# A change to a kernel

A Trainium2 kernel in raw Bass. Each change is traced through the code before it is run; then its result is given, and at the end why.

## The inputs

From the reference program:

~~~python
kernel_name = 'mk_gnn_ffn_d1_gnn_r8_162dd4'
~~~

The reference program's inputs, by name, type and shape:

~~~text
x: float32 [1250, 768]
src: int32 [21250]
dst: int32 [21250]
L0_gnn_W1: float32 [768, 2048]
L0_gnn_att_src1: float32 [4, 512]
L0_gnn_att_dst1: float32 [4, 512]
L0_gnn_b1: float32 [2048]
L0_gnn_W2: float32 [2048, 768]
L0_gnn_att_src2: float32 [1, 768]
L0_gnn_att_dst2: float32 [1, 768]
L0_gnn_b2: float32 [768]
L0_ffn_Wr: float32 [768, 8]
L0_ffn_w1: float32 [8, 768, 384]
L0_ffn_w3: float32 [8, 768, 384]
L0_ffn_w2: float32 [8, 384, 768]
L0_ffn_s1: float32 [768, 384]
L0_ffn_s3: float32 [768, 384]
L0_ffn_s2: float32 [384, 768]
~~~

## The kernel

This version passes the check below. Parts that the changes do not touch are left out, as marked.

~~~python
from contextlib import ExitStack
import numpy as np
import concourse.bass as bass
from concourse import mybir
ALU = mybir.AluOpType
ACT = mybir.ActivationFunctionType
AX = mybir.AxisListType
F32 = mybir.dt.float32
F16 = mybir.dt.float16
BF16 = mybir.dt.bfloat16
I32 = mybir.dt.int32
U32 = mybir.dt.uint32
# ... lines 13 to 18 left out
def build(nc, x, src, dst, W1, as1, ad1, b1, W2, as2, ad2, b2, Wr, w1, w3, w2, s1, s3, s2, out):
    N, D = x.shape
    NE = src.shape[0]
    H, C = as1.shape
# ... lines 23 to 25 left out
    KD = D // 128
# ... lines 27 to 42 left out
    NB = len(DB)
# ... lines 44 to 90 left out
    XTR = at(o, [128, 3, 2, KD, T], F16); o += 9024
    W1S = at(o, [128, KD, 2, C], F16); o += 12288
# ... lines 93 to 106 left out
    W1F = at(o_ct, [128, KD, C], F32)
# ... lines 108 to 125 left out
    X2T = at(o_e, [128, 2, KD, N], F16)
# ... lines 127 to 141 left out
    XGT = [at(o_e + b * 9408, [128, 2, KD, SLOTS], F16) for b in range(2)]
# ... lines 143 to 182 left out
    WRS = small([128, KD, 2, E], F16)
    WRG = small([128, KD, E], F32)
# ... lines 185 to 215 left out
    XTD = dram("xt_d", [NT, 128, 2 * KD * T], F16)
# ... lines 217 to 223 left out
    with ctx:
# ... lines 225 to 298 left out
        s_y2 = sem("y_exp")
        s_y3 = sem("y_elu")
        s_y5 = sem("h1_hi")
        s_y6 = sem("h1_lo")
        s_h1s = [sem(f"h1_stored{b}") for b in range(2)]
        s_a2 = sem("al2_part_done")
        s_a2r = sem("al2_rows_kept_then_scaled")
        s_a2c = sem("al2_columns_done")
        s_vs = sem("v2_split")
        s_w2g = [sem(f"w2_in_slot{b}") for b in range(3)]
        s_w2h = sem("w2_hi")
        s_w2l = sem("w2_lo")
        s_ht = [sem(f"h1_loaded{b}") for b in range(4)]
        s_pj2 = sem("projection2_done")
        s_h2h = sem("h2_hi")
        s_h2l = sem("h2_lo")
        s_xr = [sem(f"x_residual_loaded{j}") for j in range(NT)]
        s_xb = sem("x_plus_bias")
        s_at2 = sem("attention2_done")
        s_x2 = sem("x2_made")
        s_xn2 = sem("x2_normalised")
        s_xns = [sem(f"xn2_stored{b}") for b in range(2)]
        s_x2t = sem("x2_transposed")
        s_x2h = sem("x2T_hi")
        s_x2lo = sem("x2T_lo")
        s_wrl = sem("router_loaded")
        s_lg = sem("logits_done")
        s_lgm = sem("logits_shifted")
        s_pe = sem("probs_exp")
        s_wg = [sem(f"ffn_weights_loaded{q}") for q in range(3)]
        s_wgh = sem("ffn_weights_hi")
        s_wgl = sem("ffn_weights_lo")
        s_gdn = sem("gate_done")
        s_udn = sem("up_done")
        s_sg = sem("silu_made")
        s_gx = sem("gate_times_up")
        s_ah = sem("act_hi")
        s_alo = sem("act_lo")
        s_s3 = sem("scores_split")
        s_s3t = sem("scores_transposed")
        s_s3c = sem("scores_rows_made")
        s_sd3 = sem("shared_down_done")
        s_sdc = sem("shared_copied")
        s_sdr = sem("shared_added")
        s_rr = sem("rank_rows_done")
        s_rk = sem("rank_rows_used")
        s_ind = sem("slots_onehot_made")
        s_tk = sem("token_table_done")
        s_tok = sem("token_table_made")
        s_xg = [sem(f"rows_gathered{b}") for b in range(XGN)]
        s_xgt = sem("rows_transposed")
        s_xgh = sem("rows_hi")
        s_xgl = sem("rows_lo")
        s_ed = sem("expert_down_done")
        s_yo = sem("expert_rows_made")
        s_tkf = sem("slot_numbers_made")
        s_wsl = sem("slot_weights_made")
        s_ysc = [sem(f"expert_rows_added_to_out{b}") for b in range(4)]
        s_fin = sem("x2_and_shared_stored")
        block = ctx.enter_context(nc.Block())
        def w1_use(h, k):
            return KD * (h - 1) + k
        def w1_in(h, k):
            if h == 0:
                return W1F[:, k, :], s_wst[0], 16
            u = w1_use(h, k)
            return WST[:, u % 2, 0:C], s_wst[u % 2], 16 * (u // 2 + 1 + (1 - u % 2))
        def step(h, b, i):
            return NT * (NB * h + b) + i
        def ht_use(j):
            return (HT[0], s_ht[0], 16) if j == 0 else (HT[1 + (j - 1) % 3], s_ht[1 + (j - 1) % 3], 16 * (1 + (j - 1) // 3))
        def x_tile(h, q):
            return (Q0 + q) % NT if h == 0 else q
        def x_use(h, q):
            return Q0 + NT * h + q
        def max_row(h):
            return ROWM[:, :] if 0 < h < H else ROW[:, 0, :]
        def bank2(j):
            return (0, 2, 6)[j % 3]
        def mask_use(h, j):
# ... lines 379 to 395 stand in the diff
                return range(g - NG + W2_EARLY, g - NG + W2_EARLY + 1)
            if h == H:
                return range(W2_EARLY, NCH)
            return range(0)
        HALF = 2304
        ROWS = (slice(0, 112), slice(112, T))
        def ffn_weights(n):
            if n == 0:
                return s1, s3, s2
            return w1[n - 1], w3[n - 1], w2[n - 1]
        @block.sync
        def _(sp):
            sp.dma_start(ED[:, 0], src.rearrange("(a q p) -> q a p", a=2, p=T)).then_inc(s_edges, 16)
            sp.dma_start(ED[:, 1], dst.rearrange("(a q p) -> q a p", a=2, p=T)).then_inc(s_edges, 16)
            for n, (a, b) in enumerate(PIECES):
                for r in ROWS:
                    sp.dma_start(XA[r, a:b, :], x[T * a:T * b, :].rearrange("(i p) d -> p i d", p=T)[r]
                                 ).then_inc(s_x[n], 16)
            sp.dma_start(W1F[:, :, :], W1[:, 0:C].rearrange("(k p) c -> p k c", p=128)).then_inc(s_wst[0], 16)
            with nc.allow_non_contiguous_dma(reason="one small column load"):
                sp.dma_start(b1c[:, :], b1.rearrange("(c p) -> p c", p=128)).then_inc(s_bias, 16)
            def load_w(u, view):
                sp.wait_ge(s_wl, KD + max(u - 1, 0))
                sp.dma_start(WST[:, u % 2, :], view).then_inc(s_wst[u % 2], 16)
            def load_al(h):
                if h:
                    sp.wait_ge(s_hl, NT * h)
                for r in ROWS:
                    n = r.stop - r.start
                    sp.dma_start(AR1[r, 0, :], as1[h:h + 1, :].to_broadcast([n, C])).then_inc(s_arep, 16)
                    sp.dma_start(AR1[r, 1, :], ad1[h:h + 1, :].to_broadcast([n, C])).then_inc(s_arep, 16)
            def load_w1_rows(h, ks):
                for k in ks:
                    load_w(w1_use(h, k), W1[128 * k:128 * k + 128, C * h:C * h + C])
            def store_xt(i):
                sp.wait_ge(s_xtl, i + 1)
                sp.dma_start(XTD[i], XTR[:, i % 3].rearrange("p a k n -> p (a k n)")).then_inc(s_xts[i % 3], 16)
            def slot_uses(v):
                return 16 * (v // 3 + 1)
            def load_xt(h, q):
                v = x_use(h, q)
                i = x_tile(h, q)
                if v - 3 < NT:
                    sp.wait_ge(s_xts[v % 3], slot_uses(v - 3))
                sp.wait_ge(s_proj, v - 3 - Q0 + 1)
                if h == 0:
                    sp.wait_ge(s_xts[i % 3], slot_uses(i))
                sp.dma_start(XTR[:, v % 3].rearrange("p a k n -> p (a k n)"), XTD[i]).then_inc(s_xts[v % 3], 16)
            def load_v2(ch):
                if ch >= 3:
                    sp.wait_ge(s_vp, 2 * (ch - 2))
                sp.dma_start(WV[ch % 3][:, :], W2[128 * ch:128 * ch + 128, :]).then_inc(s_w2g[ch % 3], 16)
            load_al(0)
            for i in range(NT):
                store_xt(i)
            sp.wait_ge(s_xT, NT)
            sp.dma_start(A2R[:, 0, :], as2.to_broadcast([128, D])).then_inc(s_a2v, 16)
            sp.dma_start(A2R[:, 1, :], ad2.to_broadcast([128, D])).then_inc(s_a2v, 16)
            for ch in range(3):
                load_v2(ch)
            for q in range(3, NT):
                load_xt(0, q)
            load_w1_rows(1, range(2))
            for ch in range(3, 8):
                load_v2(ch)
            load_al(1)
            def chain_row(h):
                sp.wait_ge(s_alc, h + 1)
                sp.dma_start(ALD[h], TR[0:NT, :]).then_inc(s_ald, 16)
                sp.wait_ge(s_ald, 16 * (h + 1))
                if h:
                    sp.wait_ge(s_mu, NT * h)
                if h == H:
                    sp.wait_ge(s_p1, NT * NB * H)
                    sp.wait_ge(s_p2, NT * NB * H)
                for r in ROWS:
                    sp.dma_start(max_row(h)[r, :], ALD[h:h + 1].rearrange("o a n -> o (a n)"
                                                                          ).to_broadcast([r.stop - r.start, N])
                                 ).then_inc(s_row, 16)
            def load_masks(h, t):
                u = (NT // 2) * (h - 1) + t
                if u < 2:
                    sp.wait_ge(s_mu, NT)
                else:
                    sp.wait_ge(s_mu, NT * (1 + (u - 2) // (NT // 2)) + 2 * ((u - 2) % (NT // 2)) + 2)
                for r in ROWS:
                    sp.dma_start(MSKL[u % 2][r, :, :],
                                 MSKD[2 * t:2 * t + 2].rearrange("j p n -> p j n")[r]).then_inc(s_ml[u % 2], 16)
            def chain_shift(h):
                sp.wait_ge(s_aac, h + 1)
                sp.dma_start(AAD[h], TR[:, :]).then_inc(s_aad, 16)
                sp.wait_ge(s_aad, 16 * (h + 1))
                if h:
                    sp.wait_ge(s_p1, NT * NB * h)
                    sp.wait_ge(s_p2, NT * NB * h)
                for r in ROWS:
                    sp.dma_start(ROW[r, :, :].rearrange("p a n -> p (a n)"),
                                 AAD[h:h + 1].rearrange("o a n -> o (a n)").to_broadcast([r.stop - r.start, 2 * N])
                                 ).then_inc(s_rows, 16)
            def store_h1(k):
                h, b = divmod(k, NB)
                j0, nj = TB[b].start, len(TB[b])
                sp.wait_ge(s_y6, CH * (k + 1))
                for part in range(2):
                    sp.dma_start(H1D[j0:j0 + nj, :, part, CH * h:CH * h + CH, :].rearrange("j p c n -> p j (c n)"),
                                 H1O[k % 2][:, part, 0:nj, :, :].rearrange("p j c n -> p j (c n)")
                                 ).then_inc(s_h1s[k % 2], 16)
            chain_row(0)
            load_w1_rows(1, range(2, KD))
            for i in range(3):
                load_xt(1, i)
            for ch in range(8, NCH):
                load_v2(ch)
            for j in range(NT):
                sp.wait_ge(s_mm, j + 1)
                for r in ROWS:
                    sp.dma_start(MSKD[j, r], MSK[r, j % 2, :]).then_inc(s_ms[j % 2], 16)
            for i in range(3, 6):
                load_xt(1, i)
            chain_shift(0)
            for i in range(6, NT):
                load_xt(1, i)
            for b in range(2):
                sp.wait_ge(s_ms[b], 32 * (NT // 2))
            def load_w2(ch):
                if ch == 0:
                    sp.wait_ge(s_mu, NT * H)
                if ch >= 3:
                    sp.wait_ge(s_w2l, ch - 2)
                u = NCH + ch
                sp.dma_start(W2G[u % 3][:, :], W2[128 * ch:128 * ch + 128, :]).then_inc(s_w2g[u % 3], 16)
            for h in range(H):
                if h + 1 < H:
                    if h:
                        store_h1(NB * h - 1)
                        for i in range(3, NT):
                            load_xt(h + 1, i)
                    else:
                        for t in range(2):
                            load_masks(1, t)
                    chain_row(h + 1)
                    load_masks(h + 1, 2)
                    if h + 2 < H:
                        load_al(h + 2)
                        load_w1_rows(h + 2, range(2))
                    load_masks(h + 1, 3)
                    load_masks(h + 1, 4)
                    if h + 2 < H:
                        load_w1_rows(h + 2, range(2, KD))
                    store_h1(NB * h)
                    chain_shift(h + 1)
                    if h + 2 < H:
                        for t in range(2):
                            load_masks(h + 2, t)
                    else:
                        sp.dma_start(WRG[:, :, :], Wr.rearrange("(k p) e -> p k e", p=128)).then_inc(s_wrl, 16)
                        for ch in range(3):
                            load_w2(ch)
                    if h + 2 < H:
                        for i in range(3):
                            load_xt(h + 2, i)
                    store_h1(NB * h + 1)
                else:
                    store_h1(NB * h - 1)
                    store_h1(NB * h)
                    for ch in range(3, 6):
                        load_w2(ch)
            def load_ht(j):
                place, arrived, value = ht_use(j)
                if j == 0:
                    sp.wait_ge(s_h1s[(NB * H - 3) % 2], 32 * ((NB * H - 3) // 2 + 1))
                    sp.wait_ge(s_h1s[(NB * H - 4) % 2], 32 * ((NB * H - 4) // 2 + 1))
                    sp.wait_ge(s_p6, NT * NB * H)
                elif j == 1:
                    sp.wait_ge(s_a2, NB * H - 1)
                    sp.wait_ge(s_h1s[(NB * H - 2) % 2], 32 * ((NB * H - 2) // 2 + 1))
                elif j == 2:
                    sp.wait_ge(s_a2, NB * H)
                    sp.wait_ge(s_h1s[(NB * H - 1) % 2], 32 * ((NB * H - 1) // 2 + 1))
                elif j >= 4:
                    sp.wait_ge(s_pj2, j - 2)
                sp.dma_start(place[:, :, :, :].rearrange("p a c n -> p (a c n)"),
                             H1D[j].rearrange("p a c n -> p (a c n)")).then_inc(arrived, 16)
            load_ht(0)
            for ch in range(6, 8):
                load_w2(ch)
            store_h1(NB * H - 2)
            for ch in range(8, 11):
                load_w2(ch)
            load_ht(1)
            load_w2(11)
            store_h1(NB * H - 1)
            for ch in range(12, NCH):
                load_w2(ch)
            load_ht(2)
            sp.wait_ge(s_w2l, NCH)
            for t in range(2):
                load_masks(H, t)
            chain_row(H)
            load_ht(3)
            for t in range(2, 5):
                load_masks(H, t)
            load_ht(4)
            chain_shift(H)
            for j in range(5, NT):
                load_ht(j)
            sp.wait_ge(s_pj2, NT)
            for r in ROWS:
                sp.dma_start(B2R[r, :], b2.rearrange("(o d) -> o d", o=1).to_broadcast([r.stop - r.start, D])
                             ).then_inc(s_bias, 16)
            for j in range(NT):
                for r in ROWS:
                    sp.dma_start(X2[r, j, :], x[T * j:T * j + T, :][r]).then_inc(s_xr[j], 16)
            sp.wait_ge(s_p4, NT * NB * (H + 1))
            def weight_part(n, q):
                w = ffn_weights(n)[q]
                place = WG0 if n == 0 and q < 2 else WG
                sp.dma_start(place[:, HALF * q:HALF * q + HALF].rearrange("p (k i) -> p k i", i=w.shape[1]),
                             w.rearrange("(k p) i -> p k i", p=128)).then_inc(s_wg[q], 16)
            weight_part(0, 0)
            weight_part(0, 1)
            def store_xn(i):
                sp.wait_ge(s_xn2, i + 1)
                for r in ROWS:
                    sp.dma_start(XND[T * i:T * i + T, :][r], XN2[r, i % 2, :]).then_inc(s_xns[i % 2], 16)
            for i in range(NT - 1):
                store_xn(i)
            sp.wait_ge(s_at2, NT)
            weight_part(0, 2)
            store_xn(NT - 1)
            def load_ffn(n):
                for q in range(3):
                    sp.wait_ge(s_wgh, 3 * (n - 1) + q + 1)
                    sp.wait_ge(s_wgl, 3 * (n - 1) + q + 1)
# ... lines 630 to 641 left out
        def _(pool):
# ... lines 643 to 681 left out
            for k in range(KD):
                w = w1_in(1, k)[0]
                pool.wait_ge(s_wh, KD + k + 1)
# ... lines 685 to 758 left out
        def _(act):
# ... lines 760 to 783 left out
            for i in range(NT):
# ... lines 785 to 792 left out
                if 4 <= i < 4 + KD:
# ... lines 794 to 800 left out
            w1_hi(1, range(KD))
# ... lines 802 to 883 left out
            for h in range(H):
# ... lines 885 to 893 left out
                for g in range(NG):
                    b, c = g // (CH + 1), g % (CH + 1) - 1
                    cur = CUR_STEPS[h][g]
# ... lines 897 to 899 left out
                    if h + 1 < H:
                        p_steps(h + 1, NEXT_STEPS[h][g] // 2)
# ... lines 902 to 904 left out
                    if h + 1 < H:
                        p_steps(h + 1, NEXT_STEPS[h][g] - NEXT_STEPS[h][g] // 2)
                    if h + 2 < H and g in W1_AT:
                        w1_hi(h + 2, (W1_AT[g],))
# ... lines 909 to 1011 left out
        def _(dve):
# ... lines 1013 to 1053 left out
            def w1_lo(h, ks):
                for k in ks:
                    dve.wait_ge(s_wh, KD * h + k + 1)
# ... lines 1057 to 1072 left out
            def xt_lo(i):
# ... lines 1074 to 1078 left out
                if 4 <= i < 4 + KD:
# ... lines 1080 to 1167 left out
            def p_leaky(h, b, i):
                q = step(h, b, i)
                lo, n = DB[b]
                dve.wait_ge(s_p1, q + 1)
                V.scalar_tensor_tensor(TMP[:, q % NTMP, 0:n], ROW[:, 0, lo:lo + n], AL[:, 0, h, i:i + 1],
                                       TMP[:, q % NTMP, 0:n], ALU.add, ALU.max).then_inc(s_p2, 1)
            def p_count(h, b, i):
                q = step(h, b, i)
                lo, n = DB[b]
                dve.wait_ge(s_p3, q + 1)
                V.scalar_tensor_tensor(TMP[:, q % NTMP, 0:n], TMP[:, q % NTMP, 0:n], 1.0, CT[:, i, lo:lo + n], ALU.min,
                                       ALU.mult).then_inc(s_p4, 1)
            def p_lo(h, b, i):
                q = step(h, b, i)
                lo, n = DB[b]
                dve.wait_ge(s_p5, q + 1)
                V.tensor_tensor(P[:, i, 1, lo:lo + n], TMP[:, q % NTMP, 0:n], P[:, i, 0, lo:lo + n], ALU.subtract
                                ).then_inc(s_p6, 1)
            p_made = [0] * (H + 1)
            def p_steps(h, n):
                for u in range(p_made[h], min(p_made[h] + n, NT * NB + 2)):
                    if u < NT * NB:
                        p_leaky(h, *divmod(u, NT))
                    if 1 <= u <= NT * NB:
                        p_count(h, *divmod(u - 1, NT))
                    if 2 <= u:
                        p_lo(h, *divmod(u - 2, NT))
                p_made[h] = min(p_made[h] + n, NT * NB + 2)
            for j in range(NT):
                chain_max(0, j)
                if j % 3 == 2:
                    h_lo(1, j // 3)
            chain_shift(0)
            chain_shift_rows(0)
            def den_read(h, b):
                a = NG * h + (CH + 1) * b
                n = DB[b][1]
                dve.wait_ge(s_att, a + 1)
                V.reciprocal(RDEN[:, 0:n], PS[:, a % 4, 0:n]).then_inc(s_rd, 1)
            def att_read(h, b, c):
                a = NG * h + (CH + 1) * b + c + 1
                y = CH * (NB * h + b) + c
                n = DB[b][1]
                if c == 0:
                    dve.wait_ge(s_rd, NB * h + b + 1)
                dve.wait_ge(s_att, a + 1)
                if y >= 3:
                    dve.wait_ge(s_y6, y - 2)
                V.tensor_tensor(YB[:, y % 3, 0:n], PS[:, a % 4, 0:n], RDEN[:, 0:n], ALU.mult).then_inc(s_y1, 1)
            def y_elu(h, b, c):
                y = CH * (NB * h + b) + c
                n = DB[b][1]
                dve.wait_ge(s_y2, y + 1)
                V.scalar_tensor_tensor(YB[:, y % 3, 0:n], YB[:, y % 3, 0:n], -1.0, RB[:, 0:n], ALU.add,
                                       ALU.min).then_inc(s_y3, 1)
            def h1_lo(h, b, c):
                k = NB * h + b
                y = CH * k + c
                n, nj = DB[b][1], len(TB[b])
                dve.wait_ge(s_y5, y + 1)
                V.scalar_tensor_tensor(H1O[k % 2][:, 1, 0:nj, c, :], YB[:, y % 3, 0:n].rearrange("p (j n) -> p j n", n=T),
                                       SX, H1O[k % 2][:, 0, 0:nj, c, :], ALU.mult, ALU.subtract).then_inc(s_y6, 1)
            def w2_lo(ch):
                dve.wait_ge(s_w2h, ch + 1)
                V.scalar_tensor_tensor(W2S[ch][:, 1, :], W2G[(NCH + ch) % 3][:, :], SW, W2S[ch][:, 0, :], ALU.mult,
                                       ALU.subtract).then_inc(s_w2l, 1)
            for h in range(H):
                if h + 1 < H:
                    for i in range(NT // 3 if h == 0 else 0, NT):
                        h_lo(h + 1, i)
                        p_steps(h, PJ_STEPS[h][i])
                else:
                    p_steps(h, 2)
                maxed = 0
                for g in range(NG):
                    b, c = g // (CH + 1), g % (CH + 1) - 1
                    cur = CUR_STEPS[h][g]
                    if c < 0:
                        den_read(h, b)
                    else:
# ... lines 1248 to 1254 stand in the diff
                    p_steps(h, cur // 2)
                    if h + 1 < H:
# ... lines 1257 to 1266 stand in the diff
                    if h + 1 < H:
                        p_steps(h + 1, NEXT_STEPS[h][g] - NEXT_STEPS[h][g] // 2)
                    if c >= 0:
                        h1_lo(h, b, c)
                    if h + 2 < H and g in W1_AT:
                        w1_lo(h + 2, (W1_AT[g],))
                    for ch in w2_at(h, g):
                        w2_lo(ch)
            for ch in w2_at(H, 0):
                w2_lo(ch)
            dve.wait_ge(s_a2, NB * H)
            V.tensor_copy(A2W[:, :], PS[0:12, 4, 0:500]).then_inc(s_a2r, 1)
            dve.wait_ge(s_a2c, 1)
            AC = PS[0:T, 5, 0:2 * NT].rearrange("p (j a) -> p a j", a=2)
            V.tensor_scalar(AL[:, :, H, :], AC, 1.0 / (SX * SW), None, ALU.mult).then_inc(s_a2r, 1)
            chain_row(H)
            def h2_lo(j):
                dve.wait_ge(s_h2h, j + 1)
                b = bank2(j)
                V.memset(H2[j][:, 0, D:D + 1], 1.0).then_inc(s_h2l, 1)
                V.memset(H2[j][:, 1, D:D + 1], 0.0).then_inc(s_h2l, 1)
                V.scalar_tensor_tensor(H2[j][:, 1, 0:D].rearrange("p (a n) -> p a n", a=2),
                                       PS[0:T, b:b + 2, 0:DH], 1.0 / SW,
                                       H2[j][:, 0, 0:D].rearrange("p (a n) -> p a n", a=2), ALU.mult,
                                       ALU.subtract).then_inc(s_h2l, 1)
            dve.wait_ge(s_wh, KD * H + 1)
            V.scalar_tensor_tensor(WRS[:, :, 1, :], WRG[:, :, :], SW, WRS[:, :, 0, :], ALU.mult, ALU.subtract
                                   ).then_inc(s_wl, 1)
            h2_lo(0)
            for j in range(NT):
                chain_max(H, j)
            chain_shift(H)
            h2_lo(1)
            chain_shift_rows(H)
            for j in range(2, NT):
                p_steps(H, P2_STEPS[j])
                h2_lo(j)
            def x2t_lo(i):
                dve.wait_ge(s_x2h, i + 1)
                b = 2 * (i % 2)
                V.tensor_tensor(X2T[:, 1, :, T * i:T * i + T].rearrange("p (a k) n -> p a k n", a=2),
                                PS[:, b:b + 2, 0:375].rearrange("p a (k n) -> p a k n", n=T),
                                X2T[:, 0, :, T * i:T * i + T].rearrange("p (a k) n -> p a k n", a=2),
                                ALU.subtract).then_inc(s_x2lo, 1)
            for j in range(NT):
                dve.wait_ge(s_at2, j + 1)
                b = 4 + 2 * (j % 2)
                link(V.reciprocal(ZZ[:, j:j + 1], PS[0:T, b + 1, DH - 1:DH]))
                link(V.tensor_scalar(ZZ[:, j:j + 1], ZZ[:, j:j + 1], 1.0 / SX, None, ALU.mult))
                dve.wait_ge(s_xb, j + 1)
                link(V.scalar_tensor_tensor(X2[:, j, 0:DH + 1], PS[0:T, b, 0:DH + 1], ZZ[:, j:j + 1],
                                            X2[:, j, 0:DH + 1], ALU.mult, ALU.add))
                V.scalar_tensor_tensor(X2[:, j, DH + 1:D], PS[0:T, b + 1, 0:DH - 1], ZZ[:, j:j + 1],
                                       X2[:, j, DH + 1:D], ALU.mult, ALU.add).then_inc(s_x2, 1)
                dve.wait_ge(s_x2, j + 1)
                norm(X2, BS, MV, (j,), len(PIECES) + 1 + j)
                if j >= 2:
                    dve.wait_ge(s_x2t, j - 1)
                    dve.wait_ge(s_xns[j % 2], 32 * (j // 2))
                V.tensor_scalar(XN2[:, j % 2, :], X2[:, j, :], MV[:, j, 0:1], SD[:, j:j + 1], ALU.subtract,
                                ALU.mult).then_inc(s_xn2, 1)
                if j:
                    x2t_lo(j - 1)
            def ffn_lo(n, q):
                dve.wait_ge(s_wgh, 3 * n + q + 1)
                V.scalar_tensor_tensor(WS[n % 2][:, 1, HALF * q:HALF * q + HALF],
                                       (WG0 if n == 0 and q < 2 else WG)[:, HALF * q:HALF * q + HALF], SW,
                                       WS[n % 2][:, 0, HALF * q:HALF * q + HALF], ALU.mult, ALU.subtract
                                       ).then_inc(s_wgl, 1)
            ffn_lo(0, 0)
            x2t_lo(NT - 1)
            ffn_lo(0, 1)
            ffn_lo(0, 2)
            dve.wait_ge(s_lg, 1)
            dve.wait_ge(s_const, 23 + KD)
            link(V.tensor_scalar(LG[:, :, :], PS[0:T, 5, 0:NT * E].rearrange("p (j e) -> p j e", e=E),
                                 1.0 / (SX * SW), None, ALU.mult))
            link(V.tensor_reduce(RK[:, 0, :], LG[:, :, :], AX.X, ALU.max))
            V.tensor_tensor(LG[:, :, :], LG[:, :, :], RK[:, 0, :].unsqueeze(2).to_broadcast([T, NT, E]),
                            ALU.subtract).then_inc(s_lgm, 1)
# ... lines 1347 to 1467 left out
        def _(pe):
# ... lines 1469 to 1480 left out
            def x_T(i):
# ... lines 1482 to 1485 left out
                for k in range(KD):
# ... lines 1487 to 1510 left out
            def proj(h, tiles=range(NT)):
                pe.wait_ge(s_wl, KD * (h + 1))
                for i in tiles:
# ... lines 1514 to 1520 left out
                    for k in range(KD):
                        ins = mm3(PS[0:T, 6 + i % 2, :], lambda a: XTR[:, v % 3, a, k, :],
                                  lambda b: W1S[:, k, b, :], k == 0, k == KD - 1)
# ... lines 1524 to 1537 left out
            counts(range(T0, ET))
            pe.wait_ge(s_cs, 1)
            M(PS[:, 7, 0:1], onesf[:, :], MX[:, 0:1], start=True, stop=True).then_inc(s_once, 1)
            pe.wait_ge(s_cs, 2)
            total = pe.value_load(flag[0:1, 0:1])
            with pe.If(total != TOTAL):
                with pe.Fori(0, NC) as c:
                    pe.wait_ge(s_gk, 2 * c)
                    M(PS[0:T, 5, 0:KC], OL[:, ET, :], iok[:, 0, :], start=True, stop=False)
                    with pe.Fori(0, ET // 2) as t:
                        for u in range(2):
                            pe.wait_ge(s_go, c * ET + 2 * t + u + 1)
                            M(PS[0:T, 5, 0:KC], OL[:, bass.ds(2 * t + u, 1), :], OR[:, u, 0, :], start=False,
                              stop=False).then_inc(s_gu, 1)
                    M(PS[0:T, 5, 0:KC], OL[:, ET, :], iok[:, 0, :], start=False, stop=True).then_inc(s_gd, 1)
            pe.wait_ge(s_ctok, 2)
            for j in range(NT):
                if j >= 3:
                    pe.wait_ge(s_mm, j - 2)
                b = 2 * (j % 3)
                for i in range(NT):
                    ins = nc.tensor.transpose(PH[0:T, col16(b, i):col16(b, i) + T], CT[:, i, T * j:T * j + T], idh[0:T, 0:T])
                ins.then_inc(s_mt, 1)
                if j % 3 == 2:
                    proj(1, (j // 3,))
            pe.wait_ge(s_hl, NT + 3)
            chain_shift(0)
            proj(1, range(NT // 3, NT))
            def att(h, b, c):
                a_ = NG * h + (CH + 1) * b + c + 1
                t = a_ % 4
                lo, n = DB[b]
                if a_ >= 4:
                    k0, c0 = divmod(a_ - 4, CH + 1)
                    if c0 == 0:
                        pe.wait_ge(s_rd, k0 + 1)
                    else:
                        pe.wait_ge(s_y1, CH * k0 + c0)
                else:
                    pe.wait_ge(s_mm, NT)
                for i in range(NT):
                    if c < 0:
                        pe.wait_ge(s_p6, step(h, b, i) + 1)
                        for part in range(2):
                            ins = M(PS[:, t, 0:n], ones[:, :], P[:, i, part, lo:lo + n],
                                    start=i == 0 and part == 0, stop=i == NT - 1 and part == 1)
                    else:
                        hb = HB[h % 2]
                        for pa, pb in ((0, 0), (0, 1), (1, 0)):
                            ins = M(PS[:, t, 0:n], hb[:, i, pa, 128 * c:128 * c + 128],
                                    P[:, i, pb, lo:lo + n], start=i == 0 and pa + pb == 0,
                                    stop=i == NT - 1 and pa == 1)
                        if c == CH - 1 and i < NT - 1:
                            ins.then_inc(s_pf, 1)
                ins.then_inc(s_att, 1)
            def al2(k):
                h, b = divmod(k, NB)
                n, nj = DB[b][1], len(TB[b])
                pe.wait_ge(s_y6, CH * (k + 1))
                if k == 0:
                    pe.wait_ge(s_vs, 1)
                for c in range(CH):
                    for part in range(2):
                        ins = M(PS[0:12, 4, 0:n], V2S[:, CH * h + c, 8 - 4 * b:20 - 4 * b],
                                H1O[k % 2][:, part, 0:nj, c, :], start=k + c + part == 0,
                                stop=k == NB * H - 1 and c == CH - 1 and part == 1)
                ins.then_inc(s_a2, 1)
            def al2_columns():
                pe.wait_ge(s_a2r, 1)
                for b in range(NB):
                    for j in TB[b]:
                        lo = T * (j - TB[b].start)
                        ins = M(PS[0:T, 5, 2 * j:2 * j + 2], A2W[:, lo:lo + T], SEL[:, b, :], start=True, stop=True)
                ins.then_inc(s_a2c, 1)
            for h in range(H):
                if h and h + 1 < H:
                    proj(h + 1)
                for g in range(NG):
                    b, c = g // (CH + 1), g % (CH + 1) - 1
                    if c == CH - 1 and NB * h + b:
# ... lines 1618 to 1624 stand in the diff
                ht, arrived, value = ht_use(j)
                pe.wait_ge(arrived, value)
                if j < 2:
                    pe.wait_ge(s_y1, CH * NB * H - 2 + 2 * j)
                if j >= 3:
                    pe.wait_ge(s_h2l, 3 * (j - 2))
                b = bank2(j)
                for ch in range(NCH):
                    if j == 0:
                        pe.wait_ge(s_w2l, ch + 1)
                        if ch == 4:
                            al2(NB * H - 1)
                    if j == 1:
                        if ch == 2:
                            al2_columns()
                        if ch == 6:
                            chain_row(H)
                    for q in range(2):
                        ins = mm3(PS[0:T, b + q, 0:DH], lambda a: ht[:, a, ch, :],
                                  lambda r: W2S[ch][:, r, DH * q:DH * q + DH], ch == 0, ch == NCH - 1)
                ins.then_inc(s_pj2, 1)
                if j == 2:
                    chain_shift(H)
            def x2_T(i):
                pe.wait_ge(s_xn2, i + 1)
                if i >= 2:
                    pe.wait_ge(s_x2lo, i - 1)
                b = 2 * (i % 2)
                for k in range(KD):
                    ins = nc.tensor.transpose(PS[:, b + k // 3, T * (k % 3):T * (k % 3) + T],
                                              XN2[:, i % 2, 128 * k:128 * k + 128], idf[0:T, 0:T])
                ins.then_inc(s_x2t, 1)
            pe.wait_ge(s_aac, H + 1)
            pe.wait_ge(s_h2l, 3 * (NT - 1))
            for j in range(NT):
                if j >= 2:
                    pe.wait_ge(s_x2, j - 1)
                b = 4 + 2 * (j % 2)
                for i in range(NT):
                    if j == 0:
                        pe.wait_ge(s_h2l, 3 * (i + 1))
                    for b_ in range(NB):
                        if j == TB[b_].start:
                            pe.wait_ge(s_p6, step(H, b_, i) + 1)
                    for q, (lo, n) in enumerate(((0, DH + 1), (DH + 1, DH))):
                        ins = mm3(PS[0:T, b + q, 0:n], lambda a: P[:, i, a, T * j:T * j + T],
                                  lambda r: H2[i][:, r, lo:lo + n], i == 0, i == NT - 1)
                ins.then_inc(s_at2, 1)
                if j:
                    x2_T(j - 1)
            def logits(j):
                for k in range(KD):
                    ins = mm3(PS[0:T, 5, E * j:E * j + E], lambda a: X2T[:, a, k, T * j:T * j + T],
                              lambda r: WRS[:, k, r, :], k == 0, k == KD - 1)
                return ins
            pe.wait_ge(s_wl, KD * H + 1)
            pe.wait_ge(s_x2, NT - 1)
            pe.wait_ge(s_x2lo, NT - 2)
            for j in range(NT - 2):
                logits(j)
            x2_T(NT - 1)
            pe.wait_ge(s_x2lo, NT)
            for j in range(NT - 2, NT):
                ins = logits(j)
            ins.then_inc(s_lg, 1)
            def gate_or_up(n, q, wb, rhs, w, m):
                if n:
                    pe.wait_ge((s_sg, s_gx)[q], n)
                for k in range(KD):
                    ins = mm3(PS[:, 6 + q, 0:w],
                              lambda a: wb[:, a, HALF * q + INNER * k + 128 * m:HALF * q + INNER * k + 128 * m + 128],
                              lambda r: rhs(r, k), k == 0, k == KD - 1)
                ins.then_inc((s_gdn, s_udn)[q], 1)
            def rank_rows(r):
                j, k = divmod(r, 2)
                t = 3 * (r % 2)
                if r >= 2:
                    pe.wait_ge(s_rk, r - 1)
                else:
                    pe.wait_ge(s_s3c, 3)
# ... lines 1705 to 1757 left out
            def rows_T(g):
# ... lines 1759 to 1765 left out
                for k in range(KD):
# ... lines 1767 to 1815 left out
~~~

## The check

Each version is built for the chip and then run in the instruction-level simulator with its race detector on. The run must end, and the outputs must be finite and agree with the reference within bounds. A version can fail by a data race, a semaphore race, a deadlock, NaN or inf, wrong values, a read of memory that it has not written, or a refusal by the build. The simulator fills memory that was never written with NaN and refuses most reads of bytes that still belong to an earlier tile.

## Change 1, to the kernel above

~~~diff
--- before.py
+++ after.py
@@ -379,17 +379,19 @@
             u = (NT // 2) * (h - 1) + j // 2
             return u % 2, 32 * (u // 2 + 1)
         PJ_STEPS = [[0, 0, 0, 0, 2, 2, 2, 2, 2, 2], [1] * NT, [1] * NT]
-        CUR_STEPS = [[3, 3, 2, 2, 2, 2, 2, 2, 2, 0, 0, 0, 0, 0, 0],
-                     [2, 2, 2, 2, 2, 2, 2, 0, 0, 0, 0, 0, 0, 0, 0],
-                     [2, 2, 2, 2, 2, 2, 2, 0, 0, 0, 0, 0, 0, 0, 0],
+        CUR_STEPS = [[3, 3, 3, 3, 3, 2, 2, 1, 0, 0, 0, 0, 0, 0, 0],
+                     [3, 3, 3, 3, 3, 2, 2, 1, 0, 0, 0, 0, 0, 0, 0],
+                     [3, 3, 2, 2, 2, 2, 2, 2, 2, 0, 0, 0, 0, 0, 0],
                      [3, 3, 3, 3, 2, 2, 2, 0, 0, 0, 0, 0, 0, 0, 0]]
-        MAX_STEPS = [0, 0, 2, 2, 2, 2, 2, 0, 0, 0, 0, 0, 0, 0, 0]
-        NEXT_STEPS = [[0, 0, 0, 0, 0, 0, 0, 0, 0, 0, 0, 2, 2, 2, 2],
-                      [0, 0, 0, 0, 0, 0, 0, 0, 0, 0, 0, 2, 2, 2, 2],
+        MAX_STEPS = [[0, 0, 0, 0, 0, 2, 2, 2, 2, 2, 0, 0, 0, 0, 0],
+                     [0, 0, 0, 0, 0, 2, 2, 2, 2, 2, 0, 0, 0, 0, 0],
+                     [0, 0, 2, 2, 2, 2, 2, 0, 0, 0, 0, 0, 0, 0, 0]]
+        NEXT_STEPS = [[0, 0, 0, 0, 0, 0, 0, 0, 0, 0, 0, 0, 0, 0, 2],
+                      [0, 0, 0, 0, 0, 0, 0, 0, 0, 0, 0, 0, 0, 0, 2],
                       [0, 0, 0, 0, 0, 0, 0, 0, 0, 0, 0, 3, 3, 3, 3]]
         W2_EARLY = 8
-        W1_AT = {3: 0, 4: 1, 5: 2, 6: 3, 7: 4, 8: 5}
-        ROW_AT, SHIFT_AT = 1, 10
+        W1_AT = {4: 0, 5: 1, 9: 2, 10: 3, 11: 4, 12: 5}
+        ROW_AT, SHIFT_AT = 1, [12, 12, 10]
         P2_STEPS = [0, 0, 0, 0, 6, 6, 6, 6, 6, 2]
         def w2_at(h, g):
             if h == H - 1 and g >= NG - W2_EARLY:
@@ -1248,7 +1250,7 @@
                         att_read(h, b, c)
                     if h + 1 < H and g == ROW_AT:
                         chain_row(h + 1)
-                    if h + 1 < H and g == SHIFT_AT:
+                    if h + 1 < H and g == SHIFT_AT[h]:
                         chain_shift_rows(h + 1)
                     if h == 0 and g == CH:
                         v2_split()
@@ -1257,10 +1259,10 @@
                         p_steps(h + 1, NEXT_STEPS[h][g] // 2)
                     if c >= 0:
                         y_elu(h, b, c)
-                    if h + 1 < H and MAX_STEPS[g]:
-                        for j in range(maxed, maxed + MAX_STEPS[g]):
+                    if h + 1 < H and MAX_STEPS[h][g]:
+                        for j in range(maxed, maxed + MAX_STEPS[h][g]):
                             chain_max(h + 1, j)
-                        maxed += MAX_STEPS[g]
+                        maxed += MAX_STEPS[h][g]
                         if maxed == NT:
                             chain_shift(h + 1)
                     p_steps(h, cur - cur // 2)
@@ -1618,7 +1620,7 @@
                         al2(NB * h + b - 1)
                     if h + 1 < H and g == ROW_AT:
                         chain_row(h + 1)
-                    if h + 1 < H and g == SHIFT_AT:
+                    if h + 1 < H and g == SHIFT_AT[h]:
                         chain_shift(h + 1)
                     att(h, b, c)
             for j in range(NT):
~~~

### Trace

1. The diff, hunk by hunk.
 - Tables: `CUR_STEPS` rows 0 to 2 change. `MAX_STEPS` becomes a list per head, with heads 0 and 1 moved from g=2..6 to g=5..9. `NEXT_STEPS` rows 0 and 1 shrink from 8 steps to 2. `W1_AT` moves from {3..8} to {4,5,9,10,11,12}. `SHIFT_AT` becomes `[12, 12, 10]`. These touch TMP, P, ROW, ROWM, MSKL, WST and W1S, and semaphores s_p1 to s_p6, s_mu, s_wh, s_wl, s_wst and s_ml.
 - DVE: `g == SHIFT_AT[h]` for `chain_shift_rows(h + 1)`.
 - DVE: `MAX_STEPS[h][g]` for the `chain_max` calls and for `maxed`.
 - PE: `g == SHIFT_AT[h]` for `chain_shift(h + 1)`.
 The sync engine's issue order is unchanged.

2. Constants. `CUR_STEPS` has four rows and `if h + 1 < H` guards the three-row tables, so H = 4. The tables have 15 entries, so NG = 15. The split `g // (CH + 1)` with TB of 4, 3 and 3 tiles gives NB = 3 and CH = 4. NT is 10 (`PJ_STEPS` rows) and T is 125. KD is 6, from the six `W1_AT` entries. The index `SHIFT_AT[h]` with h=3 is never evaluated, because `h + 1 < H and` comes first; the same holds for `MAX_STEPS[h]`.

3. Step totals. `p_steps` needs NT*NB+2 = 32 per head.
 - Head 0: `PJ_STEPS[0]` for i=3..9 gives 12, and the new row gives 3*5+2+2+1 = 20. The total is 32.
 - Heads 1 and 2: 2 from `NEXT_STEPS`, 10 from `PJ_STEPS`, and 20 from either row. The total is 32.
 - Head 3: 12 + 2 + 18 = 32.
 No step is lost.

4. Does PE get P in time for the denominator groups? `den_read(h, b)` waits for `s_att`, and `att` with c<0 waits `s_p6` at `step(h, b, i) + 1`. Group b=0 needs `p_lo` for u-2 = 9, so p_made must be at least 12 before DVE reaches g=0. Head 0 has 12, head 1 has 2+10 = 12, head 2 has 12, and head 3 has 14. Group b=1 at g=5 needs 22: head 0 has 12+15 = 27, head 1 the same, and head 2 has 12+3+3+2+2+2 = 24. Group b=2 at g=10 needs 32: heads 0 and 1 reach it after g=7 and head 2 after g=8. These counts suffice, the first with nothing to spare.

5. Shift ordering. For h=0, `chain_max` runs at g=5,6,7,8,9 with two tiles each, so maxed reaches 10 at g=9 and `chain_shift(1)` is called there. PE's `chain_shift(1)` and DVE's `chain_shift_rows(1)` come at g=12, later than g=9. The first `p_steps(1, ...)` with a nonzero count is at g=14, after the rows. That order holds. The sync `chain_shift(h + 1)` waits s_p1 and s_p2 at 30*(h+1); the last `p_leaky` of head 0 is among the first 30 steps, reached by g=6. The bodies on DVE and PE are left out.

6. W1 rows against masks. DVE at g=4 now runs `w1_lo(h + 2, (W1_AT[g],))` with `W1_AT[4]` = 0. For h=0 that is `w1_lo(2, (0,))`, which begins `dve.wait_ge(s_wh, KD * h + k + 1)`, that is s_wh ≥ 6*2+0+1 = 13. The scalar engine makes that hi part in `w1_hi(h + 2, (W1_AT[g],))`, also at g=4. `w1_in(2, 0)` has u = 6*(2-1)+0 = 6, so it uses slot 0 of WST and the value 16*(3+1+1) = 80 on s_wst[0]. `W1F` gives 16, and u=0, 2 and 4 give 48 more, making 64. The last 16 come only from the load of u=6.

7. Who issues the load of u=6, and behind which waits? In the sync loop at h=0 the order is `chain_row(h + 1)`, `load_masks(h + 1, 2)`, `load_al(h + 2)`, `load_w1_rows(h + 2, range(2))`. The sync engine blocks on each `wait_ge` in this stream, so the load cannot be issued until `load_masks(1, 2)` has passed its wait. There u = 5*0+2 = 2, so the else branch applies: s_mu ≥ 10*(1+0//5) + 2*0 + 2 = 12.

8. When does s_mu reach 12? `load_masks` for u<2 waits s_mu ≥ NT, and `chain_row(h)` waits NT*h, so s_mu counts mask uses, ten per head. Values 11 and 12 belong to the masks of head 1, tiles 0 and 1, used by `chain_max(1, 0)` and `chain_max(1, 1)` on DVE. The body of `chain_max` is left out, but the wait protects slot u%2 = 0 of MSKL, which holds exactly those two tiles, so its release must follow their use. With `MAX_STEPS[0]` = [0,0,0,0,0,2,...] those calls first occur at g=5.

9. Could DVE reach g=5 without the W1 row? DVE takes its program in order. At g=4, `MAX_STEPS[0][4]` is 0, so no `chain_max` is issued; then `h1_lo(0, 0, 3)` and `w1_lo(2, (0,))` follow, and s_wh ≥ 13 blocks. The cycle is closed:
 - DVE at g=4 waits for s_wh 13 from the scalar engine.
 - The scalar engine needs row u=6 from sync.
 - Sync stands at s_mu ≥ 12.
 - s_mu 12 needs `chain_max(1, 0)` and `chain_max(1, 1)`, which stand behind the DVE wait at g=5.

 Before the change, `MAX_STEPS[2]` = 2 gave s_mu 12 at g=2, one group ahead of `W1_AT` at g=3, so this cycle was open.

10. Is there another source for the row? The earlier sync calls load `W1F` and `load_w1_rows(1, ...)`, u=0..5 only. Head 2's rows appear only in the loop. The DVE's own s_wh wait names 13, and heads 0 and 1 account for 12 of it. The lines of the scalar `w1_hi` are left out, but without a wait for the row they would read unloaded bytes of WST; `w1_in` returns the semaphore and value for that purpose.

11. Remaining W1 rows. Row k=1 at g=5 needs s_mu 12 too, which is given by the `chain_max` calls earlier in that same g. Rows k=2 and later stand behind `load_masks(1, 4)`, s_mu ≥ 16, met at g=7, before g=9. Only k=0 at g=4 is misplaced. Head h=1 repeats it: u=7 waits s_mu ≥ 22, again first met at g=5.

12. Weighing. The step totals, the denominator waits and the shift order hold. The cycle of step 9 does not depend on timing and is met in the first head's loop at g=4, before any output is stored. The engines are expected to wait on each other for ever; the one reservation is the unprinted bodies of `chain_max` and `w1_hi`.

Verdict before the run: it deadlocks (chance of passing: 4 in 100).

### Result

The version deadlocked.

~~~text
DeadlockException: Deadlock detected!
simulate(): machine quiescent with 53 timeline(s) still parked — deadlock:
  core 0 I-1805: parked on SemWait { wait: SyncWait { sync_type: semaphore, id: 119, ant_name: Some("weights_in_slot0"), wait_mode: sem_ge_imm, wait_value: Some(80), wait_reg: None }, receive_overhead_ns: 8 }
  core 0 I-379: parked on SemWait { wait: SyncWait { sync_type: semaphore, id: 148, ant_name: Some("mask_used"), wait_mode: sem_ge_imm, wait_value: Some(12), wait_reg: None }, receive_overhead_ns: 0 }
  core 0 I-4367: parked on SemWait { wait: SyncWait { sync_type: semaphore, id: 121, ant_name: Some("weight_hi_made"), wait_mode: sem_ge_imm, wait_value: Some(13), wait_reg: None }, receive_overhead_ns: 7 }
[cut]
~~~

## Trying a fix

Step 9 found this fault: weights_in_slot0 at 80 is the u=6 row, mask_used at 12 is sync's wait ahead of its load, weight_hi_made at 13 is DVE's wait at g=4. Row 0 must follow `chain_max` at g=5; row 1 then takes g=6, for both heads.

~~~diff
--- before.py
+++ after.py
@@ -391,5 +391,5 @@
                       [0, 0, 0, 0, 0, 0, 0, 0, 0, 0, 0, 3, 3, 3, 3]]
         W2_EARLY = 8
-        W1_AT = {4: 0, 5: 1, 9: 2, 10: 3, 11: 4, 12: 5}
+        W1_AT = {5: 0, 6: 1, 9: 2, 10: 3, 11: 4, 12: 5}
         ROW_AT, SHIFT_AT = 1, [12, 12, 10]
         P2_STEPS = [0, 0, 0, 0, 6, 6, 6, 6, 6, 2]
~~~

At g=5 DVE issues both `chain_max` calls before `w1_lo`, so s_mu 12, or 22 for the next head, no longer stands behind row 0. Rows 2 to 5 keep their places, and the last load needs s_wl 16, met at g=10, before `store_h1(0)` is needed at g=11. The remaining risk is a second fault in left-out bodies around the later shift, which seems modest. Chance of passing: 87 in 100.

The patched version passed the check.

The run confirms that the one-line patch ends the deadlock; the patched version was not run on a chip. The patch cures the fault and gives up only the places of rows 0 and 1, each one group later. "Row 0 must follow `chain_max` at g=5" holds for the kept tables and the sync engine's kept issue order: moving the first maxima to g=4 would also open the cycle. The forecast's use of `store_h1(0)` at g=11 rests on left-out lines.

## Why change 1 failed

The rule, from the code: each engine's stream is in order, so a wait whose increments come from later instructions of that same stream, by way of other engines, never ends.

Before the change, the first two maxima came one group ahead of the first W1 row, which protected these lines. A chip would hang too (not run); the Trainium skill's page on debugging hangs lists unsatisfiable semaphore waits as a cause.

The trace in hindsight. The forecast was right. Step 9 decided it, with the chain set up in steps 6 to 8, and these hold.

Recounted: 32 steps per head, 12, 22 and 32 needed at the three groups, 64 plus 16 in slot 0, and 16 uses by g=7 for `load_masks(1, 4)`.

Steps 8 and 10 rested on left-out bodies of `chain_max` and `w1_hi`; the parked waits on `mask_used` and `weights_in_slot0` agree with both. Step 2's sizes rest on inference from the tables, and the message agrees with KD = 6 and NT = 10; it says nothing of the others. Head 1's repeat, in step 11, was not reached in the failing run; the patched version passed through that head too, with rows 0 and 1 at g=5 and g=6. That pass also bears out step 11 in leaving rows 2 to 5 where the change put them.

To carry over. When work in an unrolled schedule moves between groups, follow each wait through the in-order load queue: if a load sits behind a buffer-free wait, the instructions that free that buffer must not depend on anything after the consumer's wait. Where they run on the consumer's own engine, they must come before that wait in its stream.
